# A change to a kernel

A Trainium2 kernel in raw Bass. Each change is traced through the code before it is run; then its result is given, and at the end why.

## The inputs

From the reference program:

~~~python
kernel_name = 'mk_prb_d2_jaxref_r8_7768d6'
~~~

The reference program's inputs, by name, type and shape:

~~~text
L0_attn_x: float32 [8, 256, 256]
L0_attn_Wq: float32 [2048, 256]
L0_attn_Wk: float32 [2048, 256]
L0_attn_Wv: float32 [2048, 256]
L0_attn_Wb: float32 [16, 256]
L0_attn_Wo: float32 [256, 2048]
L0_attn_conv_q: float32 [2048, 4]
L0_attn_conv_k: float32 [2048, 4]
L0_attn_conv_v: float32 [2048, 4]
L0_attn_rms_w: float32 [128]
L0_ffn_router_weight: float32 [8, 256]
L0_ffn_e_score_correction_bias: float32 [8]
L0_ffn_gate_w: float32 [8, 176, 256]
L0_ffn_up_w: float32 [8, 176, 256]
L0_ffn_down_w: float32 [8, 256, 176]
L0_ffn_shared_gate_w: float32 [352, 256]
L0_ffn_shared_up_w: float32 [352, 256]
L0_ffn_shared_down_w: float32 [256, 352]
L1_attn_w0: float32 [2, 128, 128]
L1_attn_w1: float32 [2, 128, 128]
L1_attn_w2: float32 [2, 128, 128]
L1_attn_W_qkv: float32 [256, 768]
L1_attn_W_lr: float32 [256, 6]
L1_attn_b_lr: float32 [6]
L1_attn_W_proj: float32 [256, 256]
L1_attn_onorm_w: float32 [128]
L1_ffn_gate_W: float32 [6, 256]
L1_ffn_W1: float32 [6, 256, 176]
L1_ffn_b1: float32 [6, 176]
L1_ffn_W2: float32 [6, 176, 256]
L1_ffn_b2: float32 [6, 256]
~~~

## The kernel

This version passes the check below. Parts that the changes do not touch are left out, as marked.

~~~python
from collections import namedtuple
from contextlib import ExitStack
import numpy as np
import concourse.bass as bass
from concourse import mybir
F32 = mybir.dt.float32
BF16 = mybir.dt.bfloat16
U32 = mybir.dt.uint32
ALU = mybir.AluOpType
ACT = mybir.ActivationFunctionType
AX = mybir.AxisListType
P = 128
D = 256
KD = D // P
NB, S = 8, 256
T = NB * S
NT = T // P
BLK = 512
NBLK = T // BLK
TPB = BLK // P
# ... lines 21 to 24 left out
E0, F0, NG0 = 8, 176, 4
# ... lines 26 to 33 left out
H1, CH = 2, 64
NCH = S // CH
NP = NB // 2
NM = 3
NS_A, NS_B, NS_C = 3.4445, -4.775, 2.0315
BASE_LR_INV = float(np.log(np.expm1(0.01)))
# ... lines 40 to 48 stand in the diff
    level = []
    for s in LEVELS:
        low = (i // s == j // s + 1) & ((j // s) % 2 == 0)
        halves = [v.reshape(P, -1, 2, s)[:, :, n].reshape(P, P // 2) for n, v in enumerate((low, low.T))]
        level.append(np.stack(halves, 1))
    return gram, np.stack(level, 1).astype(np.uint32)
Unit = namedtuple("Unit", "n b h")
def build(nc, a, out):
    with ExitStack() as ctx:
        def sb(name, shape, dt=F32):
            return ctx.enter_context(nc.sbuf_tensor(name, shape, dt))
        def sem(name):
            return ctx.enter_context(nc.semaphore(name))
        bank = [ctx.enter_context(nc.psum_tensor(f"bank{i}", [P, 512], F32)) for i in range(8)]
        X = sb("X", [P, NT, D])
        xnT = sb("xnT", [P, KD, T])
        ident = sb("ident", [P, P])
        identb = sb("identb", [P, P], BF16)
# ... lines 67 to 70 left out
        ln_row = sb("ln_row", [P, 2, TPB, D])
        half_neg = sb("half_neg", [P, 64])
        half_pos = sb("half_pos", [P, 64])
        wbr = sb("wbr", [P, KD, NH + E0])
        bias0 = sb("bias0", [P, E0])
# ... lines 76 to 82 stand in the diff
        xsum = sb("xsum", [P, KD, NB])
        lg = sb("lg", [1, NB, E1])
        lge = sb("lge", [1, NB, E1])
        lmx = sb("lmx", [1, NB])
        lgt = sb("lgt", [1, NB, E1, E1])
# ... lines 88 to 90 left out
        lpick = sb("lpick", [1, NB, E1])
        tw = sb("tw", [1, NB, TOP1])
        tidf = sb("tidf", [1, NB, TOP1])
        tid = sb("tid", [1, NB, TOP1], mybir.dt.int32)
        s_x = sem("x_loaded")
# ... lines 96 to 104 stand in the diff
        ln_kept0, ln_kept1 = sem("ln_kept0"), sem("ln_kept1")
        rt = sem("small_steps")
        moe_w = sem("moe_weights")
        m_gate, m_up, m_cw = sem("moe_gate"), sem("moe_up"), sem("moe_cw")
        m_silu, m_h, m_prod = sem("moe_silu"), sem("moe_h"), sem("moe_prod")
        m_down, m_added = sem("moe_down"), sem("moe_added")
        s_out = sem("stored")
        ectx = ExitStack()
        def esb(name, shape, dt=F32):
            return ectx.enter_context(nc.sbuf_tensor(name, shape, dt))
# ... lines 115 to 122 left out
        cw3 = esb("cw3", [P, NT, 3, E0], BF16)
        wg = esb("wg", [P, KD, FT0 * P])
        wu = esb("wu", [P, KD, FT0 * P])
        wd = esb("wd", [P, FT0, D])
        esel = esb("esel", [3 * E0, ROUTED], BF16)
# ... lines 128 to 133 stand in the diff
            return actx.enter_context(nc.sbuf_tensor(name, shape, dt))
        NC = 2
# ... lines 136 to 201 left out
        Q_EPS = L2_EPS * RMS_EPS * HD
# ... lines 203 to 208 stand in the diff
        wn6r = tsb("wn6r", [P, NM * H1])
        w1p = tsb("w1p", [P, NP, 4, P])
        lrz = tsb("lrz", [P, NCH, NP, 6])
        lra = tsb("lra", [P, NCH, NP, 6])
# ... lines 213 to 221 stand in the diff
        vT = tsb("vT", [P, NP, 2, P])
        th = tsb("th", [P, NP, 2, P])
# ... lines 224 to 230 stand in the diff
        gtot = tsb("gtot", [P, NP, NM * 4])
# ... lines 232 to 241 left out
        onw = tsb("onw", [P, 1])
# ... lines 243 to 245 left out
        LA = tsb("LA", [P, NP, NM, 2, P])
        wlr = tsb("wlr", [P, KD, 6])
# ... lines 248 to 253 stand in the diff
        winit = flat[:, 0:2 * nw].rearrange("p (a m h d) -> p a m h d", a=2, m=NM, h=H1)
        wisq = flat[:, 2 * nw:3 * nw].rearrange("p (m h d) -> p m h d", m=NM, h=H1)
        tT, o1T, y1 = th, th, dgate
        ydram = nc.dram_tensor("attn1_rows", (NB, S, D), F32, kind="Internal").ap()
        t_const = sem("ttt_constants")
        t_exp = sem("exponentials")
        (t_xc, t_qkv, t_silu, t_nq, t_nqr, t_nqs, t_qkn, t_turn, t_turnk, t_gate, t_act, t_oms, t_f,
         t_h, t_kl, t_grad, t_gk, t_gtk, t_gsA, t_gsD, t_tot, t_gn, t_grn, t_Xs) = (sem("t_" + n) for n in (
            "xc qkv silu qk_sum qk_norm qk_inv qk_normed turned turned_kept gates gates_kept one_minus_s factor "
            "hidden k_lr grads g_kept0 g_kept1 g_sums0 g_sums1 g_total g_norm g_inverse X_scaled").split())
        (t_T, t_Tk, t_P, t_Pk, t_A, t_Ak, t_A2, t_Bm, t_BX, t_Xn, t_upd, t_wsA, t_wsD, t_wrt, t_wsc, t_wnew, t_wturn, t_wk) = (
            sem("t_" + n) for n in ("XT XT_kept X X_kept A A_kept A2 B BX X_next w_added w_sums0 w_sums1 w_root w_scale w_new "
                                    "w_turned w_kept").split())
        (t_gq, t_sq, t_t, t_tturn, t_tk, t_o, t_ok, t_osum, t_oms2, t_oinv, t_on, t_oturn, t_oTk, t_y, t_yk, t_st) = (
            sem("t_" + n) for n in ("gate_q silu_q mixed mixed_turned mixed_kept o o_kept o_sum o_mean o_inv o_normed "
                                    "o_turned oT_kept y y_kept y_stored").split())
        t_h1 = sem("t_hidden_lr")
        t_updD = sem("t_w_added_dve")
# ... lines 272 to 280 left out
        def slot(t):
            return [(kind, m, r) for m in range(NM) for n, (kind, r) in enumerate(CHAIN) if START[m] + n == t]
# ... lines 283 to 285 left out
            return bank[2 * p + LANE[m]]
# ... lines 287 to 304 stand in the diff
        pe_proj, pe_norm, pe_gram, pe_inv, pe_solve, pe_sums, pe_y = (sem(n) for n in (
            "projected", "norms_summed", "grams", "inverse_steps", "solve_steps", "O_sums", "Y"))
        act_tap0, act_silu, act_sqq, act_kx, act_gq0, act_gq1, act_gb, act_t1, act_bv, act_u, act_ot, act_osq, act_y = (sem(n) for n in (
            "tap0", "silued", "q_squared", "KX_scaled", "Gq_first_scaled", "Gq_second_scaled", "Gb_kept", "T1_kept", "bv_kept", "u0_kept", "O_kept", "O_squared", "Y_scaled"))
        dve_conv, dve_scale, dve_gk, dve_mm, dve_res, dve_w, dve_r1, dve_mean = (sem(n) for n in (
            "conv_taps", "key_scales", "Gk_kept", "MM_updated", "residual", "u_refined", "R1", "O_sums_kept"))
        pool_sq, pool_root, pool_mask, pool_b0, pool_rm, pool_osum, pool_orms, pool_x = (sem(n) for n in (
            "k_squared", "key_norms", "Gq_masked", "first_rhs", "R_minus_u", "q_squares_added", "O_inverse_rms", "Y_added"))
        block = ctx.enter_context(nc.Block())
        xcT = xnT[:].rearrange("p k (c b s) -> p k c b s", c=NCH, b=NB)
# ... lines 315 to 321 left out
        def turned_from(n, kk, g):
            if n == 0:
                return bank[2 * (g % 2) + kk][:]
            return second_bank(g, kk)[:].rearrange("p (b c s) -> p b c s", b=2, c=NCH)
        @block.sync
        def _(sp):
            sp.sem_inc(t_st, 16)
            for g in range(NBLK):
# ... lines 330 to 336 stand in the diff
            for dst, src in ((wq1[:], "wq1"), (wlr[:], "wlr"), (blr[:], "blr"), (wpj[:], "wpj"), (onw[:], "onw"), (winit, "winit")):
                sp.dma_start(dst, a[src]).then_inc(t_const, 16)
            sp.wait_ge(m_added, 2 * NBLK + 1)
            for dst, src in ((rmsw, "rmsw"), (gmask, "gmask"), (lmask, "lmask")):
                sp.dma_start(dst[:], a[src]).then_inc(a_const, 16)
            def load_identity(u):
                need(sp, pe_solve, 12 * (u.n - NBLK) + 11)
                sp.dma_start(MM[:, u.b].rearrange("p a i t -> p (a i t)"), a["eye8"]).then_inc(w_eye[u.b], 16)
            def load_head(h):
                load_identity(Unit(NBLK * h, 0, h))
                need(sp, pe_proj, 3 * NBLK * h - 1)
                sp.dma_start(hw[:, :, KEY:QRY + 1], a["hw"][bass.ds(h, 1), :, :, KEY:QRY + 1].rearrange("o p k t c -> p (o k) t c")).then_inc(w_kq, 16)
                need(sp, dve_conv, 9 * NBLK * h - 3)
                sp.dma_start(hc[:], a["hc"][bass.ds(h, 1), :, KEY:QRY + 1].rearrange("o p t c -> p (o t) c")).then_inc(w_kqtaps, 16)
                need(sp, pe_proj, 3 * NBLK * h)
                sp.dma_start(hw[:, :, VAL:], a["hw"][bass.ds(h, 1), :, :, VAL:].rearrange("o p k t c -> p (o k) t c")).then_inc(w_v, 16)
                need(sp, dve_conv, 9 * NBLK * h)
                sp.dma_start(hcv[:], a["hc"][bass.ds(h, 1), :, VAL:].rearrange("o p t c -> p (o t) c")).then_inc(w_vtaps, 16)
                for b in range(1, NBLK):
                    load_identity(Unit(NBLK * h + b, b, h))
                need(sp, pe_y, 2 * NBLK * h)
                sp.dma_start(ho[:], a["ho"][bass.ds(h, 1)].rearrange("o p n -> p (o n)")).then_inc(w_o, 16)
# ... lines 359 to 394 stand in the diff
            def ln_turn(g):
# ... lines 396 to 411 left out
            def rate_logits(p):
# ... lines 413 to 419 left out
                if p == NP - 1:
                    last.then_inc(pe_once, 1)
# ... lines 422 to 429 stand in the diff
            pe.wait_ge(ln_kept1, NBLK + 2)
            w = NH + E0
# ... lines 432 to 435 left out
            last.then_inc(pe_once, 1)
# ... lines 437 to 441 left out
            last.then_inc(pe_once, 1)
# ... lines 443 to 656 left out
            pe.wait_ge(*t_half)
# ... lines 658 to 679 left out
            def turn_qkv(c):
                for p in range(NP):
                    pe.wait_ge(t_qkn, NP * c + p + 1)
                    pe.wait_ge(t_silu, NP * (2 * c + 1) + p + 1)
                    for j in range(4):
                        last = pe.transpose(bank[2 * p][:, j * P:(j + 1) * P], qk[:, p, j, :], ident[:])
                    last.then_inc(t_turn, 1)
                for p in range(NP):
                    pe.wait_ge(t_turnk, NP * 2 * c + p + 1)
# ... lines 689 to 694 stand in the diff
                    pe.wait_ge(t_turnk, NP * (2 * c + 1) + p + 1)
                    pe.wait_ge(t_yk, NP * c + p + 1)
                    heads(A, 2 * P, lambda h: qkT[:, p, 2 + h, :], lambda i: w02[:, p, i].rearrange("p a d -> p (a d)"), p, None)
                    heads(B, P, lambda h: vT[:, p, h, :], lambda i: wT[:, 2, p, i, :], p, t_gate)
                for half, weights in enumerate(((0, 1), (2,))):
                    for p in range(NP):
# ... lines 701 to 707 left out
                        for b in range(2):
                            rows = slice(b * CH, (b + 1) * CH)
# ... lines 710 to 714 left out
                        last.then_inc(t_grad, 1)
# ... lines 716 to 727 left out
                for t in range(SLOTS):
                    for kind, m, r in slot(t):
                        for p in range(NP):
# ... lines 731 to 739 left out
                            elif kind == "A":
                                if r == 0:
                                    pe.wait_ge(t_Tk, count("T", m, 0))
# ... lines 743 to 751 left out
                            elif kind == "P":
                                pe.wait_ge(t_Xn, count("X", m, 0))
                                turn_fours(o, XgT[:, m, p], t_P)
                    for kind, m in BESIDE.get(t, ()):
                        for p in range(NP):
                            if kind == "W":
                                pe.wait_ge(t_wnew, NP * (NM * c + m) + p + 1)
                                if m == 0:
                                    pe.wait_ge(t_Xn, NP * (2 * NM * c + nth("X", 1, 1)) + p + 1)
# ... lines 761 to 774 left out
                for p in range(NP):
                    pe.wait_ge(t_tk, NP * c + p + 1)
                    pe.wait_ge(t_wk, NP * (NM * c + 2) + p + NP + 1)
# ... lines 778 to 783 stand in the diff
                        last = pe.transpose(bank[2 * p + 1][:, h * P:(h + 1) * P], on1[:, p, h, :], ident[:])
# ... lines 785 to 790 stand in the diff
                        last = pe.matmul(bank[2 * p + 1][:, 0:D], o1T[:, p, h, :], wpj[:, h, :], start=(h == 0), stop=(h == H1 - 1))
                    last.then_inc(t_y, 1)
                if nxt:
# ... lines 794 to 799 left out
            for e in range(E1):
                for kk in range(KD):
                    last = pe.matmul(bank[7][0:1, e * NB:(e + 1) * NB], gw1[:, kk, e:e + 1], xsum[:, kk, :],
                                     start=(kk == 0), stop=(kk == KD - 1))
            last.then_inc(pe_once, 1)
            pe.wait_ge(*t_plain)
            pe.wait_ge(*f_gatek)
# ... lines 807 to 855 stand in the diff
                    last = act.activation(turned_place(1, kk, g)[:, b], turned_from(1, kk, g)[:, b], ACT.Copy,
# ... lines 857 to 862 left out
            act.activation(sig0[:].rearrange("p t e -> p (t e)"), bank[2][:, 0:NT * (NH + E0)], ACT.Sigmoid).then_inc(act_once, 1)
# ... lines 864 to 867 left out
            with act.Fori(0, NBLK) as b:
                for f in range(FT0):
                    act.wait_ge(m_gate, b * FT0 + f + 1)
                    act.wait_ge(m_h, b * FT0 + f + 1)
                    act.activation(sg0[:, f % 2, :], bank[f % 2][:], ACT.Silu).then_inc(m_silu, 1)
# ... lines 873 to 877 left out
            def silu(u, t):
                act.wait_ge(dve_conv, 9 * u.n + 3 * NTH[t] + 3)
                act.activation(raw[:, u.b % 2, t, :], cv[:, t, :], ACT.Silu).then_inc(act_silu, 1)
# ... lines 881 to 985 left out
            def silu_qk(c):
                for p in range(NP):
                    act.wait_ge(t_qkv, NP * 2 * c + p + 2)
                    act.activation(qk[:, p].rearrange("p a d -> p (a d)"), bank[2 * p][:], ACT.Silu).then_inc(t_silu, 1)
            def silu_v(c):
                for p in range(NP):
                    act.wait_ge(t_qkv, NP * (2 * c + 1) + p + 2)
                    act.activation(vv[:, p].rearrange("p a d -> p (a d)"), bank[2 * p][:, 0:2 * P], ACT.Silu).then_inc(t_silu, 1)
            def keep_turned(c):
                for p in range(NP):
                    act.wait_ge(t_turn, NP * 2 * c + p + 1)
                    act.activation(qkT[:, p].rearrange("p a d -> p (a d)"), bank[2 * p][:], ACT.Copy).then_inc(t_turnk, 1)
# ... lines 998 to 1003 stand in the diff
                    gh = bank[2 * p][:].rearrange("p (h a d) -> p h a d", h=H1, a=2)
                    act.activation(hb1[:, p], gh[:, :, 1, :], ACT.Copy)
                    act.activation(th[:, p], gh[:, :, 0, :], ACT.Tanh, scale=0.5)
                    act.activation(sg1[:, p], gh[:, :, 0, :], ACT.Silu).then_inc(t_act, 1)
                    act.wait_ge(t_act, NP * c + p + 1)
                    act.activation(th[:, p], th[:, p], ACT.Copy, scale=-0.5, bias=0.5).then_inc(t_oms, 1)
                act.activation(table[:], onesP[:, 0:1], ACT.Sqrt)
                for half, weights in enumerate(((0, 1), (2,))):
                    for p in range(NP):
                        act.wait_ge(t_grad, NP * (2 * c + half) + p + 1)
# ... lines 1014 to 1026 left out
                for t in range(SLOTS):
# ... lines 1028 to 1038 left out
                    for kind, m in BESIDE.get(t, ()):
                        if kind == "N":
# ... lines 1041 to 1045 left out
                            last.then_inc(t_wsA, 1)
# ... lines 1047 to 1054 stand in the diff
                                o = bank[2 * p + (m < 2)][:].rearrange("p (i d) -> p i d", i=4)
                                act.activation(w02[:, p, :, m, :] if m < 2 else w1p[:, p], o, ACT.Copy).then_inc(t_wk, 1)
                            elif kind == "G":
                                act.wait_ge(t_gq, NP * c + p + 1)
                                gh = bank[2 * p + 1][:].rearrange("p (h a d) -> p h a d", h=H1, a=2)
                                act.activation(sg1[:, p], gh[:, :, 0, :], ACT.Silu).then_inc(t_sq, 1)
# ... lines 1061 to 1065 left out
                    if not nxt and t == GATE_SLOT:
                        act.wait_ge(t_exp, 3)
                        act.activation(lge[:], lg[:], ACT.Exp).then_inc(t_exp, 1)
                for p in range(NP):
                    act.wait_ge(t_o, NP * c + p + 1)
# ... lines 1071 to 1076 stand in the diff
                                   scale=onw[:, 0:1]).then_inc(t_oTk, 1)
                if nxt:
                    silu_v(c + 1)
                for p in range(NP):
                    act.wait_ge(t_y, NP * c + p + 1)
                    act.activation(y1[:, p].rearrange("p a d -> p (a d)"), bank[2 * p + 1][:, 0:D], ACT.Copy).then_inc(t_yk, 1)
# ... lines 1083 to 1089 left out
            act.activation(lra[:], lra[:], ACT.Exp, scale=-1.0).then_inc(t_exp, 1)
# ... lines 1091 to 1113 stand in the diff
                    dve.wait_ge(pool_x, 2 * (UNITS - NBLK + g) + 2)
                for t in tiles:
                    last = dve.bn_stats(ln_st[:, t, :], X[:, t, :])
# ... lines 1117 to 1144 left out
            def step(ins):
                nonlocal steps
                steps += 1
                ins.then_inc(rt, 1)
                dve.wait_ge(rt, steps)
# ... lines 1150 to 1180 left out
            with dve.Fori(0, NBLK) as b:
# ... lines 1182 to 1194 left out
                for i in range(2):
                    dve.wait_ge(m_down, b * 2 + i + 2)
                    xs = X[:, bass.ds(b * TPB + 2 * i, 2), :].rearrange("p t d -> p (t d)")
# ... lines 1198 to 1316 left out
            def choose_experts():
# ... lines 1318 to 1339 left out
                dve.tensor_copy(tid[:], tidf[:]).then_inc(dve_once, 1)
                step(dve.tensor_tensor(lmx[:], tw[:, :, 0], tw[:, :, 1], ALU.add))
                step(dve.reciprocal(lmx[:], lmx[:]))
                dve.tensor_tensor(tw[:], tw[:], lmx[:].unsqueeze(2).to_broadcast([1, NB, TOP1]), ALU.mult).then_inc(dve_once, 1)
# ... lines 1344 to 1353 left out
            def norm_qk(c):
                for p in range(NP):
                    dve.wait_ge(t_nqr, NP * c + p + 1)
                    dve.tensor_scalar(nq[:, p, :], nqr[:, p, :], NORM_EPS, None, ALU.add).then_inc(t_nqs, 1)
                for p in range(NP):
                    dve.wait_ge(t_nqs, 2 * NP * c + p + 1)
                    dve.reciprocal(nqr[:, p, :], nq[:, p, :]).then_inc(t_nqs, 1)
# ... lines 1361 to 1366 stand in the diff
                    dve.scalar_tensor_tensor(RB[:, p, 0], th[:, p], 1.0, dgate[:, p], ALU.add, ALU.mult).then_inc(t_h, 1)
                for p in range(NP):
                    dve.wait_ge(t_act, NP * c + p + 1)
                    dve.wait_ge(t_st, 16 * NP * c + 16)
# ... lines 1371 to 1374 left out
                    dve.scalar_tensor_tensor(th[:, p], sg1[:, p], -1.0, th[:, p], ALU.add, ALU.mult).then_inc(t_f, 1)
# ... lines 1376 to 1378 left out
                for half, weights in enumerate(((0, 1), (2,))):
                    for p in range(NP):
                        dve.wait_ge(t_grad, NP * (2 * c + half) + p + 1)
# ... lines 1382 to 1391 left out
                for p in range(NP):
                    dve.wait_ge(t_gn, NP * c + p + 1)
                    dve.tensor_scalar(gtot[:, p, :], gnb[:, p, :], NS_EPS, None, ALU.add).then_inc(t_grn, 1)
# ... lines 1395 to 1405 left out
                for t in range(SLOTS):
                    if t == SCALE_SLOT:
                        scale(2)
                    for kind, m, r in slot(t):
                        for p in range(NP):
# ... lines 1411 to 1419 left out
                            elif kind == "U" and m == 2 and p >= NP // 2:
                                dve.wait_ge(t_Xn, NP * (2 * NM * c + nth("X", m, 1)) + p + 1)
                                dve.tensor_tensor(wT[:, m, p], wT[:, m, p], XgT[:, m, p], ALU.add).then_inc(t_updD, 1)
                    for kind, m in BESIDE.get(t, ()):
# ... lines 1424 to 1432 left out
                        elif kind == "S":
                            dve.wait_ge(t_wrt, NM * c + m + 1)
                            dve.tensor_scalar(wrt[:, m, :], wrt[:, m, :], NORM_EPS, None, ALU.add).then_inc(t_wsc, 1)
# ... lines 1436 to 1454 left out
                for p in range(NP):
                    dve.wait_ge(t_osum, NP * c + p + 1)
# ... lines 1457 to 1467 stand in the diff
            dve.tensor_copy(wn[:].rearrange("p m n (b h) -> p m (n b) h", b=2),
                            wn6r[:].rearrange("p (m h) -> p m h", m=NM).unsqueeze(2).to_broadcast([P, NM, NB, H1])).then_inc(dve_once, 1)
            dve.wait_ge(*t_w0)
# ... lines 1471 to 1477 left out
            dve.tensor_scalar(lg[:], bank[7][0:1, 0:NB * E1].rearrange("p (e b) -> p b e", e=E1), 1.0 / S, None, ALU.mult).then_inc(dve_once, 1)
# ... lines 1479 to 1484 left out
            for n in range(LOG_TERMS - 2, -1, -1):
                step(dve.scalar_tensor_tensor(y, y, 2.0 / (2 * n + 1), s2 if n else q, ALU.add, ALU.mult))
            dve.scalar_tensor_tensor(y, z, 0.0, y, ALU.max, ALU.add).then_inc(dve_once, 1)
            dve.wait_ge(*t_lrc)
# ... lines 1489 to 1528 stand in the diff
                pool.wait_ge(ln_var, g + n * NBLK + 1)
# ... lines 1530 to 1535 left out
            pool.memset(T1[:], 0.0).then_inc(pool_once, 1)
# ... lines 1537 to 1540 left out
            def add_squares(u):
# ... lines 1542 to 1544 left out
                pool.tensor_tensor(v, v, sqq[:, u.b], ALU.add).then_inc(pool_osum, 1)
# ... lines 1546 to 1548 left out
            def mask(u):
# ... lines 1550 to 1552 left out
                pool.tensor_tensor(g, g, gmask[:, P:].unsqueeze(1).unsqueeze(1).to_broadcast([P, 2, 2, P]), ALU.mult).then_inc(pool_mask, 1)
            def first_rhs(u):
                pool.wait_ge(act_bv, u.n + 1)
                pool.sem_inc(waited, 1)
# ... lines 1557 to 1566 left out
            def add_rows(u, s):
                pool.wait_ge(act_y, 2 * u.n + s + 1)
                xs = X[:, u.b * TPB + s * NC:u.b * TPB + (s + 1) * NC, :]
# ... lines 1570 to 1597 left out
            pool.memset(onesP[:], 1.0).then_inc(pool_once, 1)
            pool.wait_ge(*t_half)
# ... lines 1600 to 1612 left out
            def norm_qk(c, first=False):
# ... lines 1614 to 1616 left out
                if first:
                    pool.wait_ge(*t_plain)
                    pool.wait_ge(*t_lrc)
# ... lines 1620 to 1624 left out
            def chunk(c, nxt):
                for p in range(NP):
                    pool.wait_ge(t_act, NP * c + p + 1)
                    pool.tensor_tensor(LA[:, p, 2], hb1[:, p], sg1[:, p], ALU.mult).then_inc(t_h1, 1)
                for p in range(NP):
                    pool.wait_ge(t_h1, NP * 2 * c + p + 1)
# ... lines 1631 to 1636 stand in the diff
                            if kind == "U":
                                pool.wait_ge(t_Xn, NP * (2 * NM * c + nth("X", m, 1)) + p + 1)
                                pool.tensor_tensor(wT[:, m, p], wT[:, m, p], XgT[:, m, p], ALU.add).then_inc(t_upd, 1)
# ... lines 1640 to 1646 left out
            pool.tensor_tensor(wn6r[:], wn6[:], half_pos[:, 0:NM * H1], ALU.pow).then_inc(pool_once, 1)
            norm_qk(0, first=True)
# ... lines 1649 to 1656 stand in the diff
    def by_k(wt):
        return np.ascontiguousarray(wt.reshape(-1, P, wt.shape[1]).transpose(1, 0, 2))
    def padded(v, n):
        return np.concatenate([v, np.zeros((n - v.shape[0],) + v.shape[1:], v.dtype)], 0)
# ... lines 1661 to 1687 left out
    i["onw"] = w["L1_attn_onorm_w"].reshape(P, 1)
    w3 = np.stack([w["L1_attn_w0"], w["L1_attn_w2"], w["L1_attn_w1"]])
    i["winit"] = np.stack([w3.transpose(3, 0, 1, 2), w3.transpose(2, 0, 1, 3)], 1)
    i["gw1"] = by_k(w["L1_ffn_gate_W"].T)
# ... lines 1692 to 1701 stand in the diff
    import concourse.bacc as bacc
    from concourse.bass_utils import run_bass_kernel_spmd
    arrays = layout({k: np.asarray(v) for k, v in inputs.items()})
# ... lines 1705 to 1710 left out
~~~

## The check

Each version is built for the chip and then run in the instruction-level simulator with its race detector on. The run must end, and the outputs must be finite and agree with the reference within bounds. A version can fail by a data race, a semaphore race, a deadlock, NaN or inf, wrong values, a read of memory that it has not written, or a refusal by the build. The simulator fills memory that was never written with NaN and refuses most reads of bytes that still belong to an earlier tile.

## Change 1, to the kernel above

~~~diff
--- before.py
+++ after.py
@@ -40,9 +40,10 @@
 NORM_EPS, NS_EPS = 1e-5, 1e-7
 LOG_TERMS = 8
 E1, F1, TOP1 = 6, 176, 2
-FH = F1 - P
 FB = 4
-EW = KD * F1 + 2 + 2 * D
+FC = -(-TOP1 * F1 // P)
+FL = TOP1 * F1 - (FC - 1) * P
+FROWS = [P] * (FC - 1) + [FL]
 def attention0_masks():
     i, j = np.arange(P)[:, None], np.arange(P)[None, :]
     gram = np.concatenate([-(i < j).astype(np.float32), (i <= j).astype(np.float32)], 1)
@@ -76,7 +77,11 @@
         lt4 = sb("lt4", [P, 4, 4])
         lt8 = sb("lt8", [P, 8, 8])
         sig0 = sb("sig0", [P, NT, NH + E0])
-        cwT = sb("cwT", [3 * E0, T], BF16)
+        ones_row = sb("ones_row", [1, P])
+        twB = sb("twB", [P, NB, TOP1])
+        wcat = sb("wcat", [P, NB, FC])
+        wcat1 = sb("wcat1", [P, NB, FC])
+        owner = sb("owner", [P, TOP1, FC])
         gw1 = sb("gw1", [P, KD, E1])
         lt6 = sb("lt6", [1, E1, E1])
         iota6 = sb("iota6", [1, E1])
@@ -96,9 +101,9 @@
         s_const = sem("constants_loaded")
         pe_once, dve_once, act_once, pool_once = sem("pe_once"), sem("dve_once"), sem("act_once"), sem("pool_once")
         s_logits, s_cwturn, t_lrz, f_gate, f_wbk = ((pe_once, n + 1) for n in range(5))
-        t_w0, f_gatek, t_lrc, f_idx, f_wb = ((dve_once, n + 1) for n in range(5))
+        t_w0, f_gatek, t_lrc, f_idx, f_wb, f_wcat = ((dve_once, n + 1) for n in range(6))
         s_sig, s_cwT, t_plain = ((act_once, n + 1) for n in range(3))
-        s_half, a_eye, t_half, t_init, f_ones = ((pool_once, n + 1) for n in range(5))
+        s_half, a_eye, t_half, t_init, f_bias = ((pool_once, n + 1) for n in range(5))
         waited = sem("waited")
         ln_stats, ln_aggr, ln_var, ln_rstd = sem("ln_stats"), sem("ln_aggr"), sem("ln_var"), sem("ln_rstd")
         ln_rows, ln_turned = sem("ln_rows"), sem("ln_turned")
@@ -128,6 +133,7 @@
         sg0 = esb("sg0", [P, 2, BLK])
         pr0 = esb("pr0", [P, 2, BLK])
         hT0 = esb("hT0", [P, FT0, BLK])
+        cwT = esb("cwT", [3 * E0, T], BF16)
         ectx.close()
         actx = ExitStack()
         def asb(name, shape, dt=F32):
@@ -203,6 +209,10 @@
         tctx = ExitStack()
         def tsb(name, shape, dt=F32):
             return tctx.enter_context(nc.sbuf_tensor(name, shape, dt))
+        xc = tsb("xc", [P, KD, NP, 2, CH])
+        qk = tsb("qk", [P, NP, 4, P])
+        vv = tsb("vv", [P, NP, 2, P])
+        RB = tsb("RB", [P, NP, 2, 2, P])
         onesP = tsb("onesP", [P, P])
         table = tsb("table", [P, 1])
         wn = tsb("wn", [P, NM, NP, 4])
@@ -213,9 +223,6 @@
         lrs = tsb("lrs", [P, NCH, NP, 6])
         lrq = tsb("lrq", [P, NCH, NP, 6])
         lr = tsb("lr", [P, NCH, NP, 6])
-        xc = tsb("xc", [P, KD, NP, 2, CH])
-        qk = tsb("qk", [P, NP, 4, P])
-        vv = tsb("vv", [P, NP, 2, P])
         nq = tsb("nq", [P, NP, 4])
         nqr = tsb("nqr", [P, NP, 4])
         qkT = tsb("qkT", [P, NP, 4, P])
@@ -224,7 +231,6 @@
         sg1 = tsb("sg1", [P, NP, 2, P])
         hb1 = tsb("hb1", [P, NP, 2, P])
         dgate = tsb("dgate", [P, NP, 2, P])
-        RB = tsb("RB", [P, NP, 2, 2, P])
         XX = tsb("XX", [P, NM, NP, 2, 4, P], BF16)
         Xg, XgT = XX[:, :, :, 0], XX[:, :, :, 1]
         gsum = tsb("gsum", [P, NP, NM * 4])
@@ -248,6 +254,8 @@
         blr = tsb("blr", [P, 6])
         tctx.close()
         tq, o1, on1 = dgate, hb1, sg1
+        hidden = LA[:].rearrange("p a b c d -> p (a b c d)").rearrange("p (u b m s) -> p u b m s", u=2, b=2, m=FC)
+        hg, hs = hidden[:, 0], hidden[:, 1]
         Ab = ln_row[:].rearrange("p a t d -> p (a t d)").bitcast(BF16).rearrange("p (l n b d) -> p l n b d", l=2, n=NP, b=4)
         flat = LA[:].rearrange("p a b c d -> p (a b c d)")
         nw = NM * H1 * P
@@ -287,18 +295,12 @@
         fctx = ExitStack()
         def fsb(name, shape, dt=F32):
             return fctx.enter_context(nc.sbuf_tensor(name, shape, dt))
-        ones_row = fsb("ones_row", [1, P])
-        twB = fsb("twB", [P, NB * TOP1])
-        wcur = fsb("wcur", [P, FB, TOP1])
-        ew = fsb("ew", [P, FB, TOP1, EW])
-        eb2 = fsb("eb2", [1, FB, TOP1, D])
-        wb2 = fsb("wb2", [1, FB, D])
-        hg = fsb("hg", [P, FB, TOP1, 2, S])
+        w1c = fsb("w1c", [P, FB, KD, TOP1 * F1])
+        w2c = fsb("w2c", [P, FB, FC, D + 1])
         yat = fsb("yat", [P, FB, 2, D])
         fctx.close()
         f_ew, f_yat = [sem(f"f_weights{i}") for i in range(FB)], [sem(f"f_rows{i}") for i in range(FB)]
-        f_up, f_gelu, f_hs, f_b2, f_down, f_res1, f_res, f_cur = (sem("f_" + n) for n in (
-            "up gelu weighted bias2 down residual_sum result current_weights").split())
+        f_up, f_gelu, f_hs, f_down, f_rows, f_res = (sem("f_" + n) for n in "up gelu weighted down rows_added result".split())
         a_const = sem("attn_constants")
         w_kq, w_v, w_kqtaps, w_vtaps, w_o = (sem(n + "_loaded") for n in "wkq wv kq_taps v_taps wo".split())
         w_eye = [sem(f"eye_loaded{b}") for b in range(NBLK)]
@@ -330,7 +332,7 @@
                 sp.dma_start(X[:, g * TPB:(g + 1) * TPB, :],
                              a["x"].rearrange("(t p) d -> p t d", p=P)[:, g * TPB:(g + 1) * TPB, :]).then_inc(s_x, 16)
             for dst, src in ((ident, "ident"), (wbr, "wbr"), (bias0, "bias0"), (lt4, "lt4"), (lt8, "lt8"),
-                             (identb, "identb"), (gw1, "gw1"), (lt6, "lt6"), (iota6, "iota6")):
+                             (identb, "identb"), (gw1, "gw1"), (lt6, "lt6"), (iota6, "iota6"), (owner, "owner")):
                 sp.dma_start(dst[:], a[src]).then_inc(s_const, 16)
             for dst, src in ((wg, "wg"), (wu, "wu"), (wd, "wd"), (esel, "esel")):
                 sp.dma_start(dst[:], a[src]).then_inc(moe_w, 16)
@@ -359,36 +361,49 @@
             load_head(0)
             with sp.Fori(0, NH - 1) as h:
                 load_head(h + 1)
-            with sp.Fori(0, NCH) as c:
-                for p in range(NP):
-                    sp.wait_ge(t_yk, NP * c + NP + p + 1)
-                    sp.dma_start(ydram[2 * p:2 * p + 2, bass.ds(c * CH, CH), :], y1[:, p].rearrange("q a d -> q (a d)"))\
-                      .then_inc(t_st, 16)
+            def store_rows(c, p):
+                sp.wait_ge(t_yk, NP * c + NP + p + 1)
+                sp.dma_start(ydram[2 * p:2 * p + 2, bass.ds(c * CH, CH), :], y1[:, p].rearrange("q a d -> q (a d)")).then_inc(t_st, 16)
+            def load_experts(b):
+                if b < FB:
+                    sp.wait_ge(t_grad, 2 * NP * NCH)
+                else:
+                    sp.wait_ge(f_down, b - FB + 1)
+                par, loaded = b % FB, f_ew[b % FB]
+                for k in range(TOP1):
+                    e = sp.value_load(tid[0:1, b:b + 1, k:k + 1].rearrange("p b k -> p (b k)"), min_val=0, max_val=E1 - 1)
+                    sp.dma_start(w1c[:, par, :, k * F1:(k + 1) * F1], a["ew1"][bass.ds(e, 1)].rearrange("o p k n -> p (o k) n")).then_inc(loaded, 16)
+                    at = 0
+                    while at < F1:
+                        m, row = divmod(k * F1 + at, P)
+                        n = min(F1 - at, P - row)
+                        sp.dma_start(w2c[row:row + n, par, m, :], a["ew2"][bass.ds(e, 1), at:at + n].rearrange("o f n -> (o f) n")).then_inc(loaded, 16)
+                        at += n
+                    sp.dma_start(w2c[FL + k:FL + k + 1, par, FC - 1, 0:D], a["eb2"][bass.ds(e, 1)]).then_inc(loaded, 16)
+            def load_rows(b):
+                if b >= FB:
+                    sp.wait_ge(f_rows, b - FB + 1)
+                sp.dma_start(yat[:, b % FB], ydram[b:b + 1].rearrange("o (t p) d -> p (o t) d", p=P)).then_inc(f_yat[b % FB], 16)
+            def store(b):
+                sp.wait_ge(f_res, b + 1)
+                sp.dma_start(out.rearrange("(t p) d -> p t d", p=P)[:, 2 * b:2 * b + 2, :], X[:, 2 * b:2 * b + 2, :]).then_inc(s_out, 16)
+            with sp.Fori(0, NCH - 1) as c:
+                for p in range(NP):
+                    store_rows(c, p)
+            sp.wait_ge(*f_idx)
+            for b in range(FB):
+                load_experts(b)
+            for p in range(NP):
+                store_rows(NCH - 1, p)
             sp.wait_ge(t_st, 16 * NCH * NP + 16)
-            sp.wait_ge(*f_idx)
-            def load_experts(b, par):
-                sp.wait_ge(f_down, b + 1)
-                for k in range(TOP1):
-                    e = sp.value_load(tid[0:1, bass.ds(b, 1), k:k + 1].rearrange("p b k -> p (b k)"), min_val=0, max_val=E1 - 1)
-                    sp.dma_start(ew[:, par, k, :], a["ew"][bass.ds(e, 1)].rearrange("o p n -> (o p) n")).then_inc(f_ew[par], 16)
-                    sp.dma_start(eb2[:, par, k, :], a["eb2"][bass.ds(e, 1)]).then_inc(f_ew[par], 16)
-            def load_rows(b, par):
-                sp.wait_ge(f_res, b + 1)
-                sp.dma_start(yat[:, par], ydram[bass.ds(b, 1)].rearrange("o (t p) d -> p (o t) d", p=P)).then_inc(f_yat[par], 16)
-            def store(b, par):
-                sp.wait_ge(f_res, b + FB + 1)
-                sp.dma_start(out.rearrange("(t p) d -> p t d", p=P)[:, bass.ds(2 * b, 2), :], X[:, bass.ds(2 * b, 2), :]).then_inc(s_out, 16)
-            for par in range(FB):
-                load_experts(par, par)
-                load_rows(par, par)
-            with sp.Fori(0, NB // FB - 1) as i:
-                for par in range(FB):
-                    b = i * FB + par
-                    load_experts(b + FB, par)
-                    store(b, par)
-                    load_rows(b + FB, par)
-            for par in range(FB):
-                store(NB - FB + par, par)
+            for b in range(FB):
+                load_rows(b)
+            for b in range(NB - FB):
+                load_experts(b + FB)
+                store(b)
+                load_rows(b + FB)
+            for b in range(NB - FB, NB):
+                store(b)
             sp.wait_ge(s_out, 16 * NB)
         @block.tensor
         def _(pe):
@@ -422,8 +437,7 @@
             pe.sem_inc(ln_turned, 2)
             pe.sem_inc(t_qkv, 1)
             pe.sem_inc(m_down, 1)
-            pe.sem_inc(f_down, FB)
-            pe.wait_ge(s_const, 9 * 16)
+            pe.wait_ge(s_const, 10 * 16)
             for g in range(NBLK):
                 ln_turn(g)
             pe.wait_ge(ln_kept0, NBLK + 2)
@@ -689,6 +703,35 @@
                     for h in range(H1):
                         last = pe.transpose(bank[2 * p][:, h * P:(h + 1) * P], vv[:, p, h, :], ident[:])
                     last.then_inc(t_turn, 1)
+            def spread_weights():
+                pe.wait_ge(*s_half)
+                pe.wait_ge(*f_wb)
+                pe.matmul(bank[6][:, 0:NB * TOP1], ones_row[:], tw[:].rearrange("p b k -> p (b k)"), start=True, stop=True).then_inc(pe_once, 1)
+            def up(b):
+                pe.wait_ge(f_ew[b % FB], 16 * 8 * (b // FB + 1))
+                if b == 1:
+                    pe.wait_ge(*f_wcat)
+                elif b > 1:
+                    pe.wait_ge(f_gelu, FC * (b - 1))
+                for m, rows in enumerate(FROWS):
+                    o = bank[4 * (b % 2) + 2 * (m // 2)]
+                    for kk in range(KD):
+                        last = pe.matmul(o[0:rows, (m % 2) * S:(m % 2 + 1) * S], w1c[:, b % FB, kk, m * P:m * P + rows],
+                                         xcT[:, kk, :, b, :], start=(kk == 0), stop=(kk == KD - 1))
+                    if m != 0:
+                        last.then_inc(f_up, 1)
+            def down(b):
+                pe.wait_ge(f_hs, b + 1)
+                if b < FB:
+                    pe.wait_ge(t_yk, NP * NCH + NP)
+                else:
+                    pe.wait_ge(f_res, b - FB + 1)
+                for t in range(2):
+                    for m, rows in enumerate(FROWS):
+                        k = rows if m < FC - 1 else rows + TOP1
+                        last = pe.matmul(bank[1 + 2 * (b % FB)][:, t * D:(t + 1) * D], hs[0:k, b % 2, m, t * P:(t + 1) * P],
+                                         w2c[0:k, b % FB, m, 0:D], start=(m == 0), stop=(m == FC - 1))
+                last.then_inc(f_down, 1)
             def chunk(c, nxt):
                 for p in range(NP):
                     A, B = bank[2 * p], bank[2 * p + 1]
@@ -778,6 +821,9 @@
                     heads(bank[2 * p + 1], P, lambda h: tT[:, p, h, :], lambda i: w1p[:, p, i, :], p, t_o)
                 if nxt:
                     project_qk(c + 1)
+                else:
+                    spread_weights()
+                    up(0)
                 for p in range(NP):
                     pe.wait_ge(t_on, NP * c + p + 1)
                     for h in range(H1):
@@ -785,6 +831,8 @@
                     last.then_inc(t_oturn, 1)
                 if nxt:
                     project_v(c + 1)
+                else:
+                    up(1)
                 for p in range(NP):
                     pe.wait_ge(t_oTk, NP * c + p + 1)
                     for h in range(H1):
@@ -807,49 +855,16 @@
             with pe.Fori(0, NCH - 1) as c:
                 chunk(c, True)
             chunk(NCH - 1, False)
-            pe.wait_ge(*f_ones)
-            pe.wait_ge(t_yk, NP * NCH + 4)
-            pe.wait_ge(*f_wb)
-            pe.matmul(bank[7][:, 0:NB * TOP1], ones_row[:], tw[:].rearrange("p b k -> p (b k)"), start=True, stop=True)\
-              .then_inc(pe_once, 1)
-            def up(i, par):
-                b = FB * i + par
-                pe.wait_ge(f_ew[par], 16 * 2 * TOP1 * i + 16 * 2 * TOP1)
-                pe.wait_ge(f_gelu, TOP1 * b + 2)
-                for k in range(TOP1):
-                    o = bank[2 * (par % 2) + k]
-                    for m, rows in enumerate((P, FH)):
-                        for kk in range(KD):
-                            last = pe.matmul(o[0:rows, m * S:(m + 1) * S], ew[:, par, k, kk * F1 + m * P:kk * F1 + m * P + rows],
-                                             xcT[:, kk, :, bass.ds(b, 1), :].rearrange("p c b s -> p c (b s)"), start=(kk == 0), stop=(kk == KD - 1))
-                    last.then_inc(f_up, 1)
-            def down(i, par):
-                b = FB * i + par
-                pe.wait_ge(f_hs, TOP1 * b + TOP1)
-                pe.wait_ge(f_b2, b + 1)
-                pe.wait_ge(f_res1, b + 1)
-                for t in range(2):
-                    o = bank[4 + par][:, t * D:(t + 1) * D]
-                    for k in range(TOP1):
-                        for m, rows in enumerate((P, FH)):
-                            pe.matmul(o, hg[0:rows, par, k, m, t * P:(t + 1) * P],
-                                      ew[0:rows, par, k, KD * F1 + 2 + m * D:KD * F1 + 2 + (m + 1) * D],
-                                      start=(k == 0 and m == 0), stop=False)
-                    last = pe.matmul(o, ones_row[:], wb2[:, par, :], start=False, stop=True)
-                last.then_inc(f_down, 1)
-            with pe.Fori(0, NB // FB) as i:
-                up(i, 0)
-                for par in range(FB):
-                    if par + 1 < FB:
-                        up(i, par + 1)
-                    down(i, par)
+            for b in range(NB):
+                if 0 < b < NB - 1:
+                    up(b + 1)
+                down(b)
         @block.scalar
         def _(act):
             act.sem_inc(ln_kept0, 2)
             act.sem_inc(m_silu, 2)
             act.sem_inc(t_yk, NP)
             act.sem_inc(t_wk, NP)
-            act.sem_inc(f_gelu, 2 * TOP1)
             def second_keep(g, kk):
                 act.wait_ge(ln_turned, NBLK + 2 * g + kk + 3)
                 for b in range(2):
@@ -998,6 +1013,14 @@
                 for p in range(NP):
                     act.wait_ge(t_turn, NP * (2 * c + 1) + p + 1)
                     act.activation(vT[:, p].rearrange("p a d -> p (a d)"), bank[2 * p][:, 0:2 * P], ACT.Copy).then_inc(t_turnk, 1)
+            def gelu(b):
+                if b > 1:
+                    act.wait_ge(f_hs, b - 1)
+                for m, rows in enumerate(FROWS):
+                    act.wait_ge(f_up, (FC - 1) * b + max(m, 1))
+                    o = bank[4 * (b % 2) + 2 * (m // 2)]
+                    act.activation(hg[0:rows, b % 2, m, :], o[0:rows, (m % 2) * S:(m % 2 + 1) * S], ACT.Gelu, bias=w2c[0:rows, b % FB, m, D:D + 1])\
+                       .then_inc(f_gelu, 1)
             def chunk(c, nxt):
                 for p in range(NP):
                     act.wait_ge(t_gate, NP * c + p + 1)
@@ -1047,8 +1070,8 @@
                             act.wait_ge(t_wsA, NM * c + m + 1)
                             act.wait_ge(t_wsD, NM * c + m + 1)
                             act.activation(wrt[:, m, :], wsum[:, m, :], ACT.Sqrt).then_inc(t_wrt, 1)
-                            if m == 2 and nxt:
-                                act.activation(table[:], onw[:], ACT.Silu)
+                            if m == 2:
+                                act.activation(table[:], onw[:], ACT.Silu if nxt else ACT.Gelu)
                         for p in range(NP):
                             if kind == "W":
                                 act.wait_ge(t_wturn, NP * (NM * c + m) + p + 1)
@@ -1071,6 +1094,8 @@
                     act.activation(o1[:, p].rearrange("p h d -> p (h d)"), bank[2 * p + 1][:, 0:2 * P], ACT.Copy).then_inc(t_ok, 1)
                 if nxt:
                     silu_qk(c + 1)
+                else:
+                    gelu(0)
                 for p in range(NP):
                     act.wait_ge(t_oturn, NP * c + p + 1)
                     act.activation(o1T[:, p].rearrange("p h d -> p (h d)"), bank[2 * p + 1][:, 0:2 * P], ACT.Copy,
@@ -1091,23 +1116,13 @@
             with act.Fori(0, NCH - 1) as c:
                 chunk(c, True)
             chunk(NCH - 1, False)
-            with act.Fori(0, NB // FB) as i:
-                for par in range(FB):
-                    b = FB * i + par
-                    act.wait_ge(f_down, b + 1)
-                    for k in range(TOP1):
-                        act.wait_ge(f_up, TOP1 * b + k + 1)
-                        o = bank[2 * (par % 2) + k]
-                        bias = ew[:, par, k, KD * F1:KD * F1 + 2]
-                        act.activation(hg[:, par, k, 0, :], o[:, 0:S], ACT.Gelu, bias=bias[:, 0:1])
-                        act.activation(hg[0:FH, par, k, 1, :], o[0:FH, S:2 * S], ACT.Gelu, bias=bias[0:FH, 1:2]).then_inc(f_gelu, 1)
+            for b in range(1, NB):
+                gelu(b)
         @block.vector
         def _(dve):
             dve.sem_inc(ln_kept1, 2)
             dve.sem_inc(m_h, 2)
             dve.sem_inc(m_added, 1)
-            dve.sem_inc(f_res1, FB)
-            dve.sem_inc(f_res, FB)
             def norm_stats(g, n):
                 k, tiles = g + n * NBLK, range(g * TPB, (g + 1) * TPB)
                 if n == 1:
@@ -1361,6 +1376,30 @@
                 for p in range(NP):
                     dve.wait_ge(t_nqs, 2 * NP * c + NP + p + 1)
                     dve.tensor_tensor(qk[:, p], qk[:, p], spread(nqr[:, p, :], 4), ALU.mult).then_inc(t_qkn, 1)
+            def batch_weights():
+                dve.wait_ge(*f_wbk)
+                step(dve.tensor_copy(twB[:].rearrange("p b k -> p (b k)"), bank[6][:, 0:NB * TOP1]))
+                def of(k):
+                    return (twB[:, :, k:k + 1].to_broadcast([P, NB, FC]), owner[:, k, :].unsqueeze(1).to_broadcast([P, NB, FC]))
+                step(dve.tensor_tensor(wcat1[:], *of(0), ALU.mult))
+                step(dve.tensor_tensor(wcat[:], *of(1), ALU.mult))
+                dve.tensor_tensor(wcat[:], wcat[:], wcat1[:], ALU.add).then_inc(dve_once, 1)
+            def weigh(b):
+                if b == 0:
+                    dve.wait_ge(*f_wcat)
+                    dve.wait_ge(*f_bias)
+                if b > 1:
+                    dve.wait_ge(f_down, b - 1)
+                for m, rows in enumerate(FROWS):
+                    k = rows if m < FC - 1 else rows + TOP1
+                    dve.wait_ge(f_gelu, FC * b + m + 1)
+                    last = dve.tensor_scalar(hs[0:k, b % 2, m, :], hg[0:k, b % 2, m, :], wcat[0:k, b, m:m + 1], None, ALU.mult)
+                last.then_inc(f_hs, 1)
+            def add_results(b):
+                dve.wait_ge(f_down, b + 1)
+                dve.wait_ge(f_rows, b + 1)
+                xs = X[:, 2 * b:2 * b + 2, :].rearrange("p t d -> p (t d)")
+                dve.tensor_tensor(xs, xs, bank[1 + 2 * (b % FB)][:], ALU.add).then_inc(f_res, 1)
             def chunk(c, nxt):
                 def through_silu(p):
                     dve.wait_ge(t_f, NP * c + p + 1)
@@ -1457,11 +1496,15 @@
                     dve.tensor_scalar(o1sum[:, p, :], o1sum[:, p, :], 1.0 / P, RMS_EPS, ALU.mult, ALU.add).then_inc(t_oms2, 1)
                 if nxt:
                     qk_sums(c + 1)
+                else:
+                    batch_weights()
                 for p in range(NP):
                     dve.wait_ge(t_oinv, NP * c + p + 1)
                     dve.tensor_tensor(on1[:, p], o1[:, p], spread(o1inv[:, p, :]), ALU.mult).then_inc(t_on, 1)
                 if nxt:
                     norm_qk(c + 1)
+                else:
+                    weigh(0)
             step(dve.tensor_scalar(blr[:], blr[:], BASE_LR_INV, None, ALU.add))
             qk_sums(0)
             dve.wait_ge(*t_init)
@@ -1489,40 +1532,15 @@
             with dve.Fori(0, NCH - 1) as c:
                 chunk(c, True)
             chunk(NCH - 1, False)
-            dve.wait_ge(*f_wbk)
-            step(dve.tensor_copy(twB[:], bank[7][:, 0:NB * TOP1]))
-            def weigh(i, par):
-                b = FB * i + par
-                dve.wait_ge(f_down, b + 1)
-                dve.tensor_copy(wcur[:, par, :], twB[:, bass.ds(b * TOP1, TOP1)]).then_inc(f_cur, 1)
-                dve.wait_ge(f_cur, 2 * b + 1)
-                dve.wait_ge(f_ew[par], 16 * 2 * TOP1 * i + 16 * 2 * TOP1)
-                dve.tensor_scalar(wb2[:, par, :], eb2[:, par, 0, :], wcur[0:1, par, 0:1], None, ALU.mult).then_inc(f_cur, 1)
-                dve.wait_ge(f_cur, 2 * b + 2)
-                dve.scalar_tensor_tensor(wb2[:, par, :], eb2[:, par, 1, :], wcur[0:1, par, 1:2], wb2[:, par, :], ALU.mult, ALU.add)\
-                   .then_inc(f_b2, 1)
-                for k in range(TOP1):
-                    dve.wait_ge(f_gelu, TOP1 * b + k + 1 + 2 * TOP1)
-                    w = wcur[:, par, k:k + 1]
-                    dve.tensor_scalar(hg[:, par, k, 0, :], hg[:, par, k, 0, :], w, None, ALU.mult)
-                    dve.tensor_scalar(hg[0:FH, par, k, 1, :], hg[0:FH, par, k, 1, :], w[0:FH], None, ALU.mult).then_inc(f_hs, 1)
-            def add_results(i, par):
-                b = FB * i + par
-                dve.wait_ge(f_down, b + FB + 1)
-                xs = X[:, bass.ds(b * 2, 2), :].rearrange("p t d -> p (t d)")
-                dve.tensor_tensor(xs, xs, bank[4 + par][:], ALU.add).then_inc(f_res1, 1)
-                dve.wait_ge(f_res1, b + FB + 1)
-                dve.wait_ge(f_yat[par], 16 * i + 16)
-                dve.tensor_tensor(xs, xs, yat[:, par].rearrange("p t d -> p (t d)"), ALU.add).then_inc(f_res, 1)
-            with dve.Fori(0, NB // FB) as i:
-                weigh(i, 0)
-                for par in range(FB):
-                    if par + 1 < FB:
-                        weigh(i, par + 1)
-                    add_results(i, par)
+            for b in range(NB):
+                if b > 0:
+                    weigh(b)
+                    add_results(b - 1)
+            add_results(NB - 1)
         @block.gpsimd
         def _(pool):
             pool.memset(half_pos[:], 0.5)
+            pool.memset(ones_row[:], 1.0)
             pool.memset(half_neg[:], -0.5).then_inc(pool_once, 1)
             pool.wait_ge(*s_half)
             def norm_root(g, n):
@@ -1631,6 +1649,12 @@
                     pool.tensor_tensor(LA[:, p, 2], LA[:, p, 2], lr_of(c, p, 1), ALU.mult).then_inc(t_h1, 1)
                 if nxt:
                     columns(c + 1)
+                else:
+                    pool.wait_ge(t_grad, 2 * NP * NCH)
+                    for par in range(2):
+                        last = pool.memset(hg[FL:FL + TOP1, par, FC - 1, :], 1.0)
+                    last.then_inc(pool_once, 1)
+                    pool.wait_ge(*f_bias)
                 for t in range(SLOTS):
                     for kind, m, r in slot(t):
                         for p in range(NP if m < 2 else NP // 2):
@@ -1649,8 +1673,10 @@
             with pool.Fori(0, NCH - 1) as c:
                 chunk(c, True)
             chunk(NCH - 1, False)
-            pool.wait_ge(t_st, 16 * NCH * NP + 16)
-            pool.memset(ones_row[:], 1.0).then_inc(pool_once, 1)
+            for b in range(NB):
+                pool.wait_ge(f_yat[b % FB], 16 * (b // FB + 1))
+                xs = X[:, 2 * b:2 * b + 2, :].rearrange("p t d -> p (t d)")
+                pool.tensor_tensor(xs, xs, yat[:, b % FB].rearrange("p t d -> p (t d)"), ALU.add).then_inc(f_rows, 1)
 def layout(w):
     f = np.float32
     bf = mybir.dt.np(BF16)
@@ -1692,10 +1718,10 @@
     r = np.arange(E1)
     i["lt6"] = (r[None, :] < r[:, None]).astype(f)[None]
     i["iota6"] = r.astype(f)[None]
-    b1 = padded(w["L1_ffn_b1"].T, 2 * P).reshape(2, P, E1).transpose(2, 1, 0)
-    w1 = w["L1_ffn_W1"].reshape(E1, KD, P, F1).transpose(0, 2, 1, 3).reshape(E1, P, KD * F1)
-    w2 = np.stack([padded(w["L1_ffn_W2"][e], 2 * P).reshape(2, P, D).transpose(1, 0, 2).reshape(P, 2 * D) for e in range(E1)])
-    i["ew"] = np.concatenate([w1, b1, w2], 2)
+    i["ew1"] = w["L1_ffn_W1"].reshape(E1, KD, P, F1).transpose(0, 2, 1, 3)
+    i["ew2"] = np.concatenate([w["L1_ffn_W2"], w["L1_ffn_b1"][:, :, None]], 2)
+    rows = np.arange(FC * P).reshape(FC, P).T
+    i["owner"] = np.stack([(rows // F1 == k) & (rows < TOP1 * F1) | (rows == TOP1 * F1 + k) for k in range(TOP1)], 1).astype(f)
     i["eb2"] = w["L1_ffn_b2"]
     return {k: np.ascontiguousarray(v) for k, v in i.items()}
 def kernel(**inputs):
~~~

### Trace

1. Hunks in order.
- Constants: `FC`=3, `FL`=352-256=96, `FROWS`=[128,128,96].
- Persistent tiles: `ones_row`, `twB`, `wcat`, `wcat1`, `owner` added; `cwT` moved to the end of `ectx`.
- Semaphore tuples: `f_wcat` is `dve_once` 6, `f_bias` is `pool_once` 5.
- `xc, qk, vv, RB` move to the front of `tctx`.
- `hg, hs` become views of `LA`. `fctx` holds `w1c, w2c, yat`.
- SP: loads `owner`; expert loads precede the last chunk's stores; the tail is unrolled.
- PE: `spread_weights` (bank 6), `up` (banks 0, 2, 4, 6), `down` (banks 1, 3, 5, 7).
- ACT: `gelu`. DVE: `batch_weights`, `weigh`, `add_results`. Pool: ones rows, then the `yat` addition.
- `layout`: `ew1`, `ew2`, `owner`.

2. Overlay. Does `fctx` hit live bytes? `w1c` is 4·2·352·4=11264 B and `w2c` is 4·3·257·4=12336 B, 23600 in all. `xc`+`qk`+`vv`+`RB` is 4096+8192+4096+8192=24576 B. The expert loads therefore stay inside these four tiles, 976 B short of the end. `yat` takes about 23600..31800, over the tail of `RB`, then `onesP`, small tiles and part of `w1p` (8192 B).

3. When are the four tiles dead? `sp.wait_ge(t_grad, 2 * NP * NCH)` is 32, the last value of `NP*(2c+half)+p+1` (4·7+3+1). The projections, norms and transposes of `qk` and `vv` precede the gradients. Next-chunk writers run only under `nxt`. The mixed path reads `qkT` and `th`. Nothing printed touches them after 32.

4. `yat` waits `t_st` at 16·16+16=272, hence all `t_yk`. Y follows the `w1p` matmuls, so those bytes are finished. The same wait covers the DRAM write-then-read of `ydram`.

5. Does the moved order disturb early loads? SP loads `wq1`, `winit` (in `LA`) and others before the MoE. The four moved tiles all stood before `XX`, so `LA` keeps its place relative to the base. `onesP` moves up by 24576 B; its memset follows the pool's attention work, whose last row additions wait on `act_y`. `cwT` lengthens `ectx` by 4096 B. The visible `ectx` tiles give about 85 KiB. The printed tiles before `LA`, with `XX` 24576 B and the weights, already stand well above that. Attention constants wait for `m_added` 2·NBLK+1. The waits before `pool.memset(T1...)` are left out, so that one overlap cannot be decided here.

6. DMA counts. k=0 gives W2 pieces (m0, row 0, 128) and (m1, row 0, 48); k=1 gives (m1, row 48, 80) and (m2, row 0, 96). With W1 and `eb2` that is 4 per k and 8 per batch, matching `16 * 8 * (b // FB + 1)`. Bias rows land at 96 and 97 of m=2. Column D there is unwritten, but `gelu` reads only rows 0:96 and `down` only 0:D. The second group on a semaphore starts after `f_down` b-3, so after the first group was consumed.

7. `LA` views: 4·3·2·128=3072=2·2·3·256. Pool writes ones to `hg[96:98]` after `t_grad` 32; start partition 96 is a quadrant boundary. `gelu` writes only 0:96 there, so the ones survive. `weigh(0)` waits `f_bias` before reading 98 rows. `owner` puts 1 at row 352+k, so `hs[96+k]` holds the weight and meets `eb2`. The values agree.

8. Once-counters. PE: `spread_weights` is the fifth, after the gate matmuls. DVE: `f_idx`, `f_wb`, then the `wcat` sum as sixth. Pool: the ones rows take the fifth place of the old `f_ones`. `ones_row` is set before `half_neg`, whose increment PE awaits as `s_half`. PE waits 10·16 on `s_const`, and DVE reads `owner` only after `f_wbk` from PE.

9. PSUM, bank 6. Is it free at `spread_weights`? The preceding loop waited `t_wk` to 44+3+4+1=52, the final total, so every turned weight is kept and the chain banks are done. `up(0)` uses banks 0 and 2 under the same wait, while o and Y use odd banks. `up(1)` writes 4 and 6 after `f_wcat`, which follows the DVE read of bank 6.

10. `up(2)` waits `f_gelu` 3, meaning `gelu(0)` is done; `up(7)` waits 18, meaning `gelu(5)`. `f_up` rises by two per batch: m=0 and m=1 wait 2b+1, m=2 waits 2b+2. Bank 0 is thus read only after both its groups finish, and PE is then in bank 2. `start` clears bits bank-wide as the Trainium skill's PSUM page states, but each group finishes before the next opens.

11. `down(0)` needs `t_yk` 16+4=20, so odd banks are clear. `down(4)` waits `f_res` 1, `down(7)` waits 4. `weigh(2)` waits `f_down` 1 for `hs` parity, and `gelu(2)` waits `f_hs` 1 for `hg` parity. DVE reads bank 1+2((b-1)%4) while PE writes another.

12. Deadlock? SP loads need `f_idx` and `t_grad`, both reached before o. DVE in chunk 3 needs `t_st` 208, from stores in the loop before the loads. PE `up(0)` → ACT `gelu(0)` → `t_oTk` → Y. PE `up(1)` needs `f_wcat`, which DVE gives before `t_on`. Late case: `up(5)` at b=4 needs load 5, after `store(0)` and `f_down` 2; `f_res` 1 follows `weigh(1)`, and `up(1)` is long done. `up(7)` at b=6 needs `f_down` 4 and `store(2)`. No cycle.

13. Residual: the pool adds `yat` to X and increments `f_rows`; DVE waits `f_rows` b+1 before its own add; the store waits `f_res`. `load_rows(b+4)` waits `f_rows` b+1. The pool never touches PSUM. The DMAs may start at partition 48, and the matmuls use K=98 from partition 0 on both operands.

14. Weighing: no fault appears in the printed lines. The riskiest new access is the expert load over `qk/vv/RB` during the last chunk, closed by `sp.wait_ge(t_grad, 2 * NP * NCH)`. The remaining doubt is the shifted overlays against unseen pool waits. A pass is forecast.

Verdict before the run: it passes the check (chance of passing: 82 in 100).

### Result

The version passed the check. It also gave the right result on a Trainium2 chip.

## Why change 1 passed

A near version failed with a data race:

~~~text
RaceCondition: Serialization hazard (Pool instruction with Q7 core 0 writing SBUF partitions 96-111 then Pool instruction with Q7 core 6 writing SBUF partitions 96-111): the earlier instruction is Pool instruction #944 and engine Pool is only synchronized with Pool instructions through #942 when the current instruction issues; two Q7 cores both reading, or both writing, the same 16 SBUF partitions at the same time can corrupt data and hang the Pool engine (seen on trn2 hardware). Make the Pool engine wait for the earlier instruction's completion before it issues the current one.
Earlier instruction:
[cut]
~~~

From that version to this one:

~~~diff
--- before.py
+++ after.py
@@ -1655,4 +1655,5 @@
                         last = pool.memset(hg[FL:FL + TOP1, par, FC - 1, :], 1.0)
                     last.then_inc(pool_once, 1)
+                    pool.wait_ge(*f_bias)
                 for t in range(SLOTS):
                     for kind, m, r in slot(t):
~~~

The fragile place is Pool's own queue in the last chunk. `pool.memset(hg[FL:FL + TOP1, par, FC - 1, :], 1.0)` starts at partition 96 (`FL` = 352 - 256) and covers two rows. Cores are counted from the operand's start, so core 0 writes them.

The next Pool compute instruction is likely the first `pool.tensor_tensor(wT[:, m, p], wT[:, m, p], XgT[:, m, p], ALU.add)`. It spans all 128 partitions from start 0, so core 6 serves 96-111. The two tiles differ, but two cores may write the same 16 partitions at once. The message states that rule. The Trainium skill's GPSIMD page supplies its ground: consecutive Pool instructions are no barrier between Q7 cores.

The line that keeps it right is `pool.wait_ge(*f_bias)`, directly after `last.then_inc(pool_once, 1)`. `f_bias` is `pool_once` at 5, which the second memset raises on completion. Core 0 serves both memsets in order, so the first is finished too.

The near version lacks only this line. Its message has core 0 writing 96-111, then core 6 writing 96-111, with Pool synchronized only through #942 while #944 is open. That #944 is a ones memset is likely; the cut message does not name the pair. The printed `t_Xn` wait guards another engine's result and does not order Pool's memset.

The trace in hindsight. The forecast was right. The outcome was reached without the decisive reason, though. Step 7 examined the memset for its start partition ("start partition 96 is a quadrant boundary") and for the later reader ("`weigh(0)` waits `f_bias` before reading 98 rows"). It never looked at the next Pool instruction, nor at Pool's own `pool.wait_ge(*f_bias)`, which is what the near version misses. Step 14 named a different access as riskiest.

Step 5 left open the overlap against waits in omitted lines, and its figure of about 85 KiB rests on `FT0`, which is not printed. The pass settles that doubt for the checker's run; the chip run gave the right result but does not by itself prove the absence of a race there.

To carry over. When a change adds a Pool instruction whose operand starts above partition 0, count its Q7 cores from that start and check that a Pool wait for its completion or an explicit drain stands before a Pool instruction with another start touches the same 16 partitions, both reading or both writing, even in a different tile. A wait on that semaphore by another engine does not order Pool with itself.
